# A change to a kernel

A Trainium2 kernel in Tile. Each change is traced through the code before it is run; then its result is given, and at the end why.

## The inputs

The reference program's inputs, by name, type and shape:

~~~text
L0_attn_x: float32 [16, 256, 128]
L0_attn_Wq: float32 [1024, 128]
L0_attn_Wk: float32 [256, 128]
L0_attn_Wv: float32 [256, 128]
L0_attn_Wo: float32 [128, 1024]
L0_attn_qA: float32 [8, 128]
L0_attn_qB: float32 [1024, 8]
L0_attn_kA: float32 [8, 128]
L0_attn_kB: float32 [256, 8]
L0_attn_vA: float32 [8, 128]
L0_attn_vB: float32 [256, 8]
L0_attn_oA: float32 [8, 1024]
L0_attn_oB: float32 [128, 8]
L0_ffn_router_w: float32 [8, 128]
L0_ffn_router_b: float32 [8]
L0_ffn_lang_w: float32 [4, 128]
L0_ffn_lang_b: float32 [4]
L0_ffn_w1: float32 [8, 128, 512]
L0_ffn_b1: float32 [8, 512]
L0_ffn_w2: float32 [8, 512, 128]
L0_ffn_b2: float32 [8, 128]
L1_attn_W_qkv: float32 [128, 384]
L1_attn_b_qkv: float32 [384]
L1_attn_W_out: float32 [128, 128]
L1_attn_b_out: float32 [128]
L1_ffn_gw: float32 [128, 32]
L1_ffn_gb: float32 [32]
L1_ffn_w1: float32 [32, 128, 64]
L1_ffn_b1: float32 [32, 64]
L1_ffn_w3: float32 [32, 128, 64]
L1_ffn_b3: float32 [32, 64]
L1_ffn_w2: float32 [32, 64, 128]
L1_ffn_b2: float32 [32, 128]
L1_ffn_sw1: float32 [128, 128]
L1_ffn_sb1: float32 [128]
L1_ffn_sw3: float32 [128, 128]
L1_ffn_sb3: float32 [128]
L1_ffn_sw2: float32 [128, 128]
L1_ffn_sb2: float32 [128]
~~~

## The kernel

This version passes the check below. Parts that the changes do not touch are left out, as marked.

~~~python
import math
from contextlib import ExitStack
import concourse.bass as bass
import concourse.tile as tile
from concourse import mybir
from concourse.ap import dram_disjoint_views
from concourse._compat import with_exitstack
F32 = mybir.dt.float32
F32R = mybir.dt.float32r
BF16 = mybir.dt.bfloat16
I32 = mybir.dt.int32
U32 = mybir.dt.uint32
AF = mybir.ActivationFunctionType
ALU = mybir.AluOpType
AX = mybir.AxisListType
PSUM = bass.MemoryType.PSUM
DRAM = bass.MemoryType.DRAM
SP = mybir.EngineType.SP
P = 128
NB = 16
NT = 32
T = NT * P
D = 128
EPS = 1e-5
HQ, HKV, HD = 16, 4, 64
E0, K0, F0, SL0 = 8, 2, 512, 256
# ... lines 27 to 30 left out
E1, K1, F1, SL1 = 32, 4, 64, 128
S1 = T * K1 // SL1 + E1
R1 = T + SL1
W1 = 4 * F1 + 1
def bc(ap, shape):
    return ap.to_broadcast(shape)
@with_exitstack
def mk_kernel(ctx, tc, a, out, stop=None):
    nc = tc.nc
    V, A, G, PE = nc.vector, nc.scalar, nc.gpsimd, nc.tensor
    const = ctx.enter_context(tc.tile_pool(name="const", bufs=1))
    ps = ctx.enter_context(tc.tile_pool(name="ps", bufs=2, space=PSUM))
    class _Small:
        pool = None
        def tile(self, *args, **kw):
            return self.pool.tile(*args, **kw)
    small = _Small()
    def small_pool(c, name):
        small.pool = c.enter_context(tc.tile_pool(name=name, bufs=3))
    def bank(tag, shape):
        t = ps.tile([P, 512], F32, tag=tag, name=tag)
        n = 1
        for s in shape:
            n *= s
        v = t[:, :n]
        if len(shape) == 2:
            v = v.rearrange("p (a b) -> p a b", a=shape[0])
        elif len(shape) == 3:
            v = v.rearrange("p (a b c) -> p a b c", a=shape[0], b=shape[1])
        return v
    def load(name, shape, src, eng=None, dt=F32):
        t = const.tile(shape, dt, name=name, tag=name)
        (eng or nc.sync).dma_start(t, src)
        return t
    ident = load("ident", [P, P], a["c_ident"])
    x_sb = const.tile([P, NT, D], F32, name="x_sb")
# ... lines 67 to 69 left out
    upper = const.tile([P, P], BF16, name="upper")
    ones = const.tile([P, P], BF16, name="ones")
    V.memset(ones, 1.0)
    half = const.tile([P, 8], F32, name="half")
# ... lines 74 to 76 left out
    zero = const.tile([P, SL0 // P * D], F32, name="zero")
    V.memset(zero, 0.0)
    def layer_norm(src, tag, pool):
        st = small.tile([P, 2, 6], F32, name="st")
        mv = small.tile([P, 2, 2], F32, name="mv")
        rs = small.tile([P, 2], F32, name="rs")
        h = pool.tile([P, 2, D], F32, name=tag, tag=tag)
        for i in range(2):
            V.bn_stats(st[:, i, :], src[:, i, :])
            V.bn_aggr(mv[:, i, :], st[:, i, :])
        G.tensor_scalar(rs, mv[:, :, 1], EPS, None, ALU.add)
        G.tensor_tensor(rs, rs, half[:, 0:2], ALU.pow)
        for i in range(2):
            V.tensor_scalar(h[:, i, :], src[:, i, :], mv[:, i, 0:1], rs[:, i : i + 1],
                            ALU.subtract, ALU.mult)
        return h
    def transpose2(h, tag):
        pt = bank(tag, [2, P])
        for i in range(2):
            PE.transpose(pt[:, i, :], h[:, i, :], ident)
        return pt
    def split_T(h, pool, tag):
        pt = transpose2(h, "m")
        hi = pool.tile([P, 2, P], F32R, name=tag + "h", tag=tag + "h")
        lo = pool.tile([P, 2, P], F32R, name=tag + "l", tag=tag + "l")
        A.copy(hi, pt)
        V.tensor_tensor(lo, pt, hi.bitcast(F32), ALU.subtract)
        return hi, lo
    def split(pool, w, shape, name):
        hi = pool.tile(shape, F32R, name=name + "_h", tag=name + "_h")
        lo = pool.tile(shape, F32R, name=name + "_l", tag=name + "_l")
        A.copy(hi, w)
        V.tensor_tensor(lo, w, hi.bitcast(F32), ALU.subtract)
        return hi, lo
    def route_common(Ek, Kk, ix, carry, tabs, b, h, views, sfx):
        pos_all, posf_all, ixf_all = tabs
        ixf = ixf_all[:, 2 * b : 2 * b + 2, :]
        V.tensor_copy(ixf, ix[:, :, 0:Kk])
        oh = small.tile([P, 2, Kk, Ek], F32, name="oh" + sfx)
        for i in range(2):
            V.tensor_tensor(oh[:, i], bc(iota[:, None, 0:Ek], [P, Kk, Ek]),
                            bc(ixf[:, i, :, None], [P, Kk, Ek]), ALU.is_equal)
        mk = small.tile([P, 2, Ek], BF16, name="mk" + sfx)
        if Kk == 2:
            V.tensor_tensor(mk, oh[:, :, 0, :], oh[:, :, 1, :], ALU.add)
        else:
            with nc.allow_low_precision("0/1 counts are exact in bfloat16"):
                V.tensor_reduce(mk, oh.rearrange("p i k e -> p i e k"), AX.X, ALU.add)
        rk = bank("m", [3, Ek])
        PE.matmul(rk[:, 0, :], upper, mk[:, 0, :], start=True, stop=True)
        PE.matmul(rk[:, 1, :], upper, mk[:, 1, :], start=True, stop=False)
        PE.matmul(rk[:, 1, :], ones, mk[:, 0, :], start=False, stop=True)
        PE.matmul(rk[:, 2, :], ones, mk[:, 0, :], start=True, stop=False)
        PE.matmul(rk[:, 2, :], ones, mk[:, 1, :], start=False, stop=True)
        pf = small.tile([P, 2, Ek], F32, name="pf" + sfx)
        V.tensor_tensor(pf, rk[:, 0:2, :], bc(carry[:, None, :], [P, 2, Ek]), ALU.add)
        V.tensor_tensor(carry, rk[:, 2, :], carry, ALU.add)
        pm = small.tile([P, 2, Kk, Ek], F32, name="pm" + sfx)
        for i in range(2):
            V.tensor_tensor(pm[:, i], oh[:, i], bc(pf[:, i, None, :], [P, Kk, Ek]), ALU.mult)
        pr = posf_all[:, 2 * b : 2 * b + 2, :]
        V.tensor_reduce(pr, pm, AX.X, ALU.add)
        V.tensor_copy(pos_all[:, 2 * b : 2 * b + 2, :], pr)
        for i in range(2):
            for k in range(Kk):
                n = (2 * b + i) * Kk + k
                G.indirect_dma_start(
                    out=views[n],
                    out_offset=bass.IndirectOffsetOnAxis(
                        ap=pos_all[:, 2 * b + i, k : k + 1], axis=0),
                    in_=h[:, i, :], in_offset=None)
    def slot_table(Ek, Rk, SLk, Sk, carry, basev, views, nv0, sfx):
        sh = int(math.log2(SLk))
        ng = (Sk + P - 1) // P
        cur = small.tile([1, Ek], I32, name="cur" + sfx)
        V.tensor_copy(cur, carry[0:1, :])
        _, tails = nc.values_load_multi_w_load_instructions(
            cur[0:1, :], engines=[SP], min_val=0, max_val=Ek * Rk - SLk,
            skip_runtime_bounds_check_because="counts are at most the token count")
# ... lines 156 to 159 left out
        cnt = small.tile([P, Ek], F32, name="cnt" + sfx)
        V.tensor_tensor(cnt, carry, basev, ALU.subtract)
        V.tensor_scalar(cnt, cnt, float(SLk - 1), None, ALU.add)
        ci = small.tile([P, Ek], I32, name="ci" + sfx)
        V.tensor_copy(ci, cnt)
        V.tensor_scalar(ci, ci, sh, None, ALU.arith_shift_right)
        nt = small.tile([P, Ek], F32, name="nt" + sfx)
        V.tensor_copy(nt, ci)
        cum = small.tile([P, Ek], F32, name="cum" + sfx)
        one = small.tile([P, Ek], F32, name="one" + sfx)
        V.memset(one, 1.0)
        V.tensor_tensor_scan(cum, one, nt, 0.0, ALU.mult, ALU.add)
        dl = small.tile([P, Ek], F32, name="dl" + sfx)
        V.tensor_tensor(dl, cum, nt, ALU.subtract)
        V.scalar_tensor_tensor(dl, dl, float(SLk), basev, ALU.mult, ALU.subtract)
        tab = small.tile([P, ng, 2], F32, name="tab" + sfx)
        cmp = small.tile([P, ng, Ek], F32, name="cmp" + sfx)
        prod = small.tile([P, ng, Ek], F32, name="prod" + sfx)
        ev = small.tile([P, ng], F32, name="ev" + sfx)
        jv = small.tile([P, ng], F32, name="jv" + sfx)
        va = small.tile([P, ng], F32, name="va" + sfx)
# ... lines 181 to 191 left out
        tp = bank("m", [ng, 128])
        for g in range(ng):
            PE.transpose(tp[0:2, g, :], tab[:, g, :], ident)
        ti = small.tile([2, ng * P], I32, name="ti" + sfx)
        V.tensor_copy(ti, tp[0:2].rearrange("p a b -> p (a b)"))
        t1 = small.tile([1, ng * P], I32, name="tr" + sfx)
        nc.sync.dma_start(t1, ti[1:2, :])
        return [ti[0:1, :], t1], dl
    def y_positions(Ek, Kk, tabs, dl, sfx):
        pos_all, posf_all, ixf_all = tabs
        CH = 256 // Ek
        for c in range(NT * Kk // CH):
            sl = lambda t: t.rearrange("p t k -> p (t k)")[:, c * CH : (c + 1) * CH]
            oh = small.tile([P, CH, Ek], F32, name="yo" + sfx)
            V.tensor_tensor(oh, bc(iota[:, None, 0:Ek], [P, CH, Ek]),
                            bc(sl(ixf_all)[:, :, None], [P, CH, Ek]), ALU.is_equal)
            V.tensor_tensor(oh, oh, bc(dl[:, None, :], [P, CH, Ek]), ALU.mult)
            ad = small.tile([P, CH], F32, name="ya" + sfx)
            V.tensor_reduce(ad, oh, AX.X, ALU.add)
            V.tensor_tensor(sl(pos_all), sl(posf_all), ad, ALU.add)
    def slot_regs(rows, s, n, lim):
        vals = []
        for r, t in enumerate(rows):
            _, v = nc.values_load_multi_w_load_instructions(
                t[0:1, s : s + n], engines=[SP], min_val=0, max_val=lim[r],
                skip_runtime_bounds_check_because="slot tables are bounded by construction")
            vals.append(v)
        return vals
    xb0 = nc.dram_tensor("xb0", [E0 * R0 + SL0, D], F32, kind="Internal").ap()
    yb0 = nc.dram_tensor("yb0", [S0 * SL0, D], F32, kind="Internal").ap()
    xv0 = dram_disjoint_views(xb0, NT * K0 + E0 + 1)
    base0 = load("base0", [P, E0], a["c_base0"])
    carry0 = load("carry0", [P, E0], a["c_base0"])
    pos0 = const.tile([P, NT, K0], I32, name="pos0")
    posf0 = const.tile([P, NT, K0], F32, name="posf0")
    ixf0 = const.tile([P, NT, K0], F32, name="ixf0")
    tabs0 = (pos0, posf0, ixf0)
    wgt0 = const.tile([P, NT, K0], F32, name="wgt0")
    nc.sync.dma_start(
        xv0[NT * K0 + E0][E0 * R0 : E0 * R0 + SL0, :].rearrange("(p i) d -> p (i d)", p=P), zero)
    with ExitStack() as c0:
        wp = c0.enter_context(tc.tile_pool(name="w0", bufs=1))
        wqh = wp.tile([P, HQ * HD], F32R, name="wqh")
        wql = wp.tile([P, HQ * HD], F32R, name="wql")
        wkvh = wp.tile([P, 512], F32R, name="wkvh")
        wkvl = wp.tile([P, 512], F32R, name="wkvl")
        wo = wp.tile([P, 8, D], F32, name="wo")
        with tc.tile_pool(name="prep", bufs=1) as pp:
            def lt(name, shape, src):
                t = pp.tile(shape, F32, name=name, tag=name)
                nc.sync.dma_start(t, src)
                return t
# ... lines 244 to 274 left out
        wk = c0.enter_context(tc.tile_pool(name="wk0", bufs=2))
        w3 = c0.enter_context(tc.tile_pool(name="wk03", bufs=3))
        small_pool(c0, "sm0")
        def ld(name, shape, src):
            t = wp.tile(shape, F32, name=name, tag=name)
            nc.sync.dma_start(t, src)
            return t
        cq = ld("cq", [P, 2, HD], a["c_cq"])
        sq = ld("sq", [P, 2, HD], a["c_sq"])
        ck = ld("ck", [P, 2, HD], a["c_ck"])
        sk = ld("sk", [P, 2, HD], a["c_sk"])
        rw = ld("rw", [P, 12], a["rw"])
        rb = ld("rb", [P, 12], a["rb"])
        rdd = [nc.dram_tensor(f"rdd{i}", [4, 256], F32, kind="Internal").ap() for i in range(4)]
        def rope(src, nh, ct, st, i):
            t1 = wk.tile([P, nh, HD], F32, name="t1", tag="t1")
            t2 = wk.tile([P, nh, HD], F32, name="t2", tag="t2")
            q = wk.tile([P, nh, HD], F32, name="qr", tag="qr")
            V.tensor_tensor(t1, src, bc(ct[:, i, None, :], [P, nh, HD]), ALU.mult)
            V.tensor_tensor(t2[:, :, 0:32], src[:, :, 32:64],
                            bc(st[:, i, None, 0:32], [P, nh, 32]), ALU.mult)
            V.tensor_tensor(t2[:, :, 32:64], src[:, :, 0:32],
                            bc(st[:, i, None, 32:64], [P, nh, 32]), ALU.mult)
            G.tensor_tensor(q, t1, t2, ALU.add)
            return q
        def proj(hi, lo, i, wh, wl, c0_, n):
            pq = bank("m", [n])
            cs = slice(c0_, c0_ + n)
            PE.matmul(pq, hi[:, i, :], wh[:, cs], start=True, stop=False)
            PE.matmul(pq, lo[:, i, :], wh[:, cs], start=False, stop=False)
            PE.matmul(pq, hi[:, i, :], wl[:, cs], start=False, stop=True)
            return pq
        def l0_qkv(b):
            h = layer_norm(x_sb[:, 2 * b : 2 * b + 2, :], "h", wk)
            hi, lo = split_T(h, wk, "hT")
            t1all = wk.tile([P, HQ, 256], F32R, name="T1", tag="T1")
            kht = wk.tile([P, HKV, 256], F32R, name="KH", tag="KH")
            klt = wk.tile([P, HKV, 256], F32R, name="KL", tag="KL")
            vt = wk.tile([P, 2, 256], F32, name="VT", tag="VT")
            ks = []
            for i in range(2):
                pk = proj(hi, lo, i, wkvh, wkvl, 0, 512)
                A.copy(vt[:, i, :], pk[:, 256:512])
                k = rope(pk[:, 0:256].rearrange("p (h d) -> p h d", h=HKV), HKV, ck, sk, i)
                kh = wk.tile([P, HKV, 2, HD], F32, name="kh", tag="kh")
                kl = wk.tile([P, HKV, 2, HD], F32, name="kl", tag="kl")
                kb_ = bc(k[:, :, None, :], [P, HKV, 2, HD])
                A.copy(kh.bitcast(F32R), kb_)
                G.tensor_tensor(kl, kb_, kh, ALU.subtract)
                ks.append((kh, kl))
            for src, dst in ((0, kht), (1, klt)):
                for c in range(2):
                    pt = bank("m", [2, 2, P])
                    for hh in range(2):
                        for i in range(2):
                            PE.transpose(pt[:, hh, i, :], ks[i][src][:, 2 * c + hh, :, :]
                                         .rearrange("p a b -> p (a b)"), ident)
                    A.copy(dst[:, 2 * c : 2 * c + 2, :], pt.rearrange("p a b c -> p a (b c)"))
            for c in range(2):
                qs = []
                for i in range(2):
                    pq = proj(hi, lo, i, wqh, wql, c * 512, 512)
                    q = rope(pq.rearrange("p (h d) -> p h d", h=8), 8, cq, sq, i)
                    qsp = wk.tile([P, 8, 2, HD], F32, name="qs", tag=f"qs{i}")
                    A.copy(qsp[:, :, 0, :].bitcast(F32R), q)
                    G.tensor_tensor(qsp[:, :, 1, :], q, qsp[:, :, 0, :], ALU.subtract)
                    qs.append(qsp)
                for d in range(4):
                    pt = bank("m", [2, 2, P])
                    for hh in range(2):
                        for i in range(2):
                            PE.transpose(pt[:, hh, i, :], qs[i][:, 2 * d + hh, :, :]
                                         .rearrange("p a b -> p (a b)"), ident)
                    h0 = 8 * c + 2 * d
                    A.copy(t1all[:, h0 : h0 + 2, :], pt.rearrange("p a b c -> p a (b c)"))
            return t1all, kht, klt, vt
        def l0_heads(b, t1all, kht, klt, vt):
            ao = wk.tile([P, 8, 256], F32, name="ao", tag="ao")
            for g in range(HKV):
                den = small.tile([P, 2, 4], F32, name="den")
                av = bank("av", [2, 256])
                for hh in range(4):
                    h = 4 * g + hh
                    sp = bank("s", [2, 256])
                    for i in range(2):
                        lh = t1all[:, h, i * P : (i + 1) * P]
                        PE.matmul(sp[:, i, :], lh, kht[:, g, :], start=True, stop=False)
                        PE.matmul(sp[:, i, :], lh, klt[:, g, :], start=False, stop=True)
                    nm = small.tile([P, 2], F32, name="nm")
                    V.tensor_reduce(nm, sp, AX.X, ALU.max, negate=True)
                    pr = w3.tile([P, 2, 256], F32, name="pr", tag="pr")
                    for i in range(2):
                        A.activation(pr[:, i, :], sp[:, i, :], AF.Exp, bias=nm[:, i : i + 1],
                                     accum_out=den[:, i, hh : hh + 1])
                    tp = bank("t", [2, 256])
                    for kt in range(2):
                        for i in range(2):
                            PE.transpose(tp[:, kt, i * P : (i + 1) * P],
                                         pr[:, i, kt * P : (kt + 1) * P], ident)
                    pt = w3.tile([P, 2, 256], F32, name="pt", tag="pt")
                    if hh % 2 == 0:
                        V.tensor_copy(pt, tp)
                    else:
                        A.copy(pt, tp)
                    s, j = 64 * (hh % 2), hh // 2
                    for kt in range(2):
                        PE.matmul(av[s : s + 64, j, :], vt[:, kt, g * HD : (g + 1) * HD],
                                  pt[:, kt, :], start=(kt == 0), stop=(kt == 1))
                rd = small.tile([P, 2, 4], F32, name="rd")
                V.reciprocal(rd, den)
                rt = bank("m", [256])
                for i in range(2):
                    PE.transpose(rt[0:4, i * P : (i + 1) * P], rd[:, i, :], ident)
                r4 = small.tile([4, 256], F32, name="r4")
                A.copy(r4, rt[0:4, :])
                dv = rdd[(b * HKV + g) % 4]
                nc.sync.dma_start(dv, r4)
                bcn = w3.tile([P, 2, 256], F32, name="bcn", tag="bcn")
                for s in range(2):
                    nc.sync.dma_start(bcn[64 * s : 64 * s + 64, :, :],
                                      bass.AP(dv.tensor, dv.offset + s * 256,
                                              [[0, 64], [512, 2], [1, 256]]))
                V.tensor_tensor(ao[:, 2 * g : 2 * g + 2, :], av, bcn, ALU.mult)
            return ao
        def l0_out(b, ao):
            po = bank("m", [2, D])
            for i in range(2):
                for j in range(8):
                    PE.matmul(po[:, i, :], ao[:, j, i * P : (i + 1) * P], wo[:, j, :],
                              start=(j == 0), stop=(j == 7))
            xb = x_sb[:, 2 * b : 2 * b + 2, :]
            V.tensor_tensor(xb, po, xb, ALU.add)
        def route0(b):
            h = layer_norm(x_sb[:, 2 * b : 2 * b + 2, :], "h2", w3)
            pt = transpose2(h, "m")
            hT = wk.tile([P, 2, P], F32, name="h2T", tag="h2T")
            A.copy(hT, pt)
            lg = bank("m", [2, 12])
            for i in range(2):
                PE.matmul(lg[:, i, :], hT[:, i, :], rw, start=True, stop=True)
            L = small.tile([P, 2, 12], F32, name="L")
            V.tensor_tensor(L, lg, bc(rb[:, None, :], [P, 2, 12]), ALU.add)
            m4 = small.tile([P, 2], F32, name="m4")
            V.tensor_reduce(m4, L[:, :, 8:12], AX.X, ALU.max, negate=True)
            e4 = small.tile([P, 2, 4], F32, name="e4")
            V.tensor_tensor(e4, L[:, :, 8:12], bc(m4[:, :, None], [P, 2, 4]), ALU.add)
            A.activation(e4, e4, AF.Exp)
            s4 = small.tile([P, 2], F32, name="s4")
            V.tensor_reduce(s4, e4, AX.X, ALU.add)
            V.reciprocal(s4, s4)
            lp5 = small.tile([P, 2, 5], F32, name="lp5")
            V.memset(lp5[:, :, 4:5], 0.0)
            V.tensor_tensor(lp5[:, :, 0:4], e4, bc(s4[:, :, None], [P, 2, 4]), ALU.mult)
            ew = small.tile([P, 2, 4], F32, name="ew")
            V.tensor_tensor(ew, lp5[:, :, 0:4], lp5[:, :, 1:5], ALU.add)
            L2 = small.tile([P, 2, 8], F32, name="L2")
            for q in range(2):
                V.scalar_tensor_tensor(L2[:, :, 4 * q : 4 * q + 4], ew, 0.1,
                                       L[:, :, 4 * q : 4 * q + 4], ALU.mult, ALU.add)
            m8 = small.tile([P, 2], F32, name="m8")
            V.tensor_reduce(m8, L2, AX.X, ALU.max, negate=True)
            e8 = small.tile([P, 2, 8], F32, name="e8")
            V.tensor_tensor(e8, L2, bc(m8[:, :, None], [P, 2, 8]), ALU.add)
            A.activation(e8, e8, AF.Exp)
            s8 = small.tile([P, 2], F32, name="s8")
            V.tensor_reduce(s8, e8, AX.X, ALU.add)
            V.reciprocal(s8, s8)
            V.tensor_tensor(e8, e8, bc(s8[:, :, None], [P, 2, 8]), ALU.mult)
            v8 = small.tile([P, 2, 8], F32, name="v8")
            ix = small.tile([P, 2, 8], U32, name="ix")
            for i in range(2):
                V.max(v8[:, i, :], e8[:, i, :])
                V.max_index(ix[:, i, :], v8[:, i, :], e8[:, i, :])
            sw = small.tile([P, 2], F32, name="sw")
            V.tensor_tensor(sw, v8[:, :, 0], v8[:, :, 1], ALU.add)
            V.reciprocal(sw, sw)
            V.tensor_tensor(wgt0[:, 2 * b : 2 * b + 2, :], v8[:, :, 0:2],
                            bc(sw[:, :, None], [P, 2, 2]), ALU.mult)
            route_common(E0, K0, ix, carry0, tabs0, b, h, xv0, "0")
        nxt = l0_qkv(0)
        for b in range(NB):
            cur = nxt
            if b + 1 < NB:
                nxt = l0_qkv(b + 1)
            ao = l0_heads(b, *cur)
            l0_out(b, ao)
            route0(b)
# ... lines 462 to 464 left out
    with ExitStack() as c0:
# ... lines 466 to 468 left out
        wr = c0.enter_context(tc.tile_pool(name="wr0", bufs=3))
        wk = c0.enter_context(tc.tile_pool(name="f0", bufs=2))
        GRP = 8
        for s in range(S0):
# ... lines 473 to 475 left out
            xg = wr.tile([P, 2, D], F32, name="xg")
            nc.sync.dma_start(xg, xb0[bass.ds(xr[j], SL0), :].rearrange("(p i) d -> p i d", p=P))
            wt = wr.tile([P, W0], F32, name="wt")
# ... lines 479 to 481 left out
            hT = wk.tile([P, 4, 256], F32, name="hTT")
# ... lines 483 to 499 left out
            yg = wr.tile([P, 2, D], F32, name="yg")
# ... lines 501 to 503 left out
    xb1 = nc.dram_tensor("xb1", [E1 * R1 + SL1, D], F32, kind="Internal").ap()
    yb1 = nc.dram_tensor("yb1", [S1 * SL1, D], F32, kind="Internal").ap()
    xv1 = dram_disjoint_views(xb1, NT * K1 + E1 + 1)
    base1 = load("base1", [P, E1], a["c_base1"])
    carry1 = load("carry1", [P, E1], a["c_base1"])
    pos1 = const.tile([P, NT, K1], I32, name="pos1")
    posf1 = const.tile([P, NT, K1], F32, name="posf1")
    ixf1 = const.tile([P, NT, K1], F32, name="ixf1")
    tabs1 = (pos1, posf1, ixf1)
    wgt1 = const.tile([P, NT, K1], F32, name="wgt1")
    const1 = ctx.enter_context(tc.tile_pool(name="const1", bufs=1))
    h4T = const1.tile([P, NB, 2, P], F32, name="h4T")
    nc.sync.dma_start(xv1[NT * K1 + E1][E1 * R1 : E1 * R1 + SL1, :], zero[:, 0:D])
    with ExitStack() as c1:
        wp = c1.enter_context(tc.tile_pool(name="w1", bufs=1))
        wk = c1.enter_context(tc.tile_pool(name="wk1", bufs=2))
        w3 = c1.enter_context(tc.tile_pool(name="wk13", bufs=3))
        small_pool(c1, "sm1")
        def ld(name, shape, src):
            t = wp.tile(shape, F32, name=name, tag=name)
            nc.sync.dma_start(t, src)
            return t
# ... lines 526 to 529 left out
        on1 = wp.tile([1, P], F32R, name="on1")
# ... lines 531 to 535 left out
        NBUF = 2
        QS, KS, VS = [], [], []
        for n in range(NBUF):
            for lst, nm_ in ((QS, "QS"), (KS, "KS"), (VS, "VS")):
                t = wp.tile([P, 2, H1, 32], F32, name=f"{nm_}{n}")
# ... lines 541 to 545 left out
        def stackT(src, tag):
            dst = wk.tile([P, 4, 256], F32R, name=tag, tag=tag)
            for c in range(2):
                pt = bank("m", [2, 2, P])
                for gg in range(2):
                    g = 2 * c + gg
                    for i in range(2):
                        PE.transpose(pt[:, gg, i, :], src[:, i, 4 * g : 4 * g + 4, :]
                                     .rearrange("p a b -> p (a b)"), ident)
                A.copy(dst[:, 2 * c : 2 * c + 2, :], pt.rearrange("p a b c -> p a (b c)"))
            return dst
        def l1_attn(b):
            qs, ks, vs = QS[b % NBUF], KS[b % NBUF], VS[b % NBUF]
            xb = x_sb[:, 2 * b : 2 * b + 2, :]
            for i in range(2):
                for k in range(K0):
                    yk = w3.tile([P, D], F32, name="yk", tag=f"yk{k}")
# ... lines 563 to 568 left out
            h = layer_norm(xb, "h3", wk)
# ... lines 570 to 588 left out
            nm = small.tile([P, 2, H1], F32, name="nm1")
# ... lines 590 to 602 left out
            avs = wk.tile([P, 4, 256], F32, name="avs")
            for g in range(4):
# ... lines 605 to 607 left out
                for j in range(4):
# ... lines 609 to 614 left out
                    pt = w3.tile([P, 2, 256], F32, name="pt1", tag=f"pt{j}")
# ... lines 616 to 623 left out
            o = wk.tile([P, 2, H1, D1], F32, name="o1")
            for i in range(2):
# ... lines 626 to 629 left out
                rd = small.tile([P, H1], F32, name="rd1")
# ... lines 631 to 636 left out
            oT = wk.tile([P, 2, P], F32, name="oT")
            A.copy(oT, pt)
            xo = wk.tile([P, 2, D], F32, name="xo")
# ... lines 640 to 644 left out
        def route1(b):
            h = layer_norm(x_sb[:, 2 * b : 2 * b + 2, :], "h4", w3)
            pt = transpose2(h, "m")
            hT = h4T[:, b]
            A.copy(hT, pt)
            lg = bank("m", [2, E1])
            for i in range(2):
                PE.matmul(lg[:, i, :], hT[:, i, :], gw, start=True, stop=True)
            L = small.tile([P, 2, E1], F32, name="L1")
            V.tensor_tensor(L, lg, bc(gb[:, None, :], [P, 2, E1]), ALU.add)
            m = small.tile([P, 2], F32, name="mm1")
            V.tensor_reduce(m, L, AX.X, ALU.max, negate=True)
            e = small.tile([P, 2, E1], F32, name="e1")
            V.tensor_tensor(e, L, bc(m[:, :, None], [P, 2, E1]), ALU.add)
            A.activation(e, e, AF.Exp)
            s = small.tile([P, 2], F32, name="s1")
            V.tensor_reduce(s, e, AX.X, ALU.add)
            V.reciprocal(s, s)
            sc = small.tile([P, 2, E1], F32, name="sc1")
            V.tensor_tensor(sc, e, bc(s[:, :, None], [P, 2, E1]), ALU.mult)
            s4 = sc.rearrange("p i (g c) -> p (i g) c", c=4)
            pa = small.tile([P, 16, 6], F32, name="pa1")
            V.tensor_tensor(pa[:, :, 0:2], s4[:, :, 0:2], s4[:, :, 2:4], ALU.add)
            V.tensor_tensor(pa[:, :, 2:5], s4[:, :, 0:3], s4[:, :, 1:4], ALU.add)
            V.tensor_tensor(pa[:, :, 5:6], s4[:, :, 0:1], s4[:, :, 3:4], ALU.add)
            gs = small.tile([P, 2, 8], F32, name="gs1")
            V.tensor_reduce(gs.rearrange("p i g -> p (i g)"), pa, AX.X, ALU.max)
            gv = small.tile([P, 2, 8], F32, name="gv1")
            gi = small.tile([P, 2, 8], U32, name="gi1")
            for i in range(2):
                V.max(gv[:, i, :], gs[:, i, :])
                V.max_index(gi[:, i, :], gv[:, i, :], gs[:, i, :])
            gf = small.tile([P, 2, 4], F32, name="gf1")
            V.tensor_copy(gf, gi[:, :, 0:4])
            gk = small.tile([P, 2, 8, 4], F32, name="gk1")
            for i in range(2):
                V.tensor_tensor(gk[:, i], bc(iota[:, 0:8, None], [P, 8, 4]),
                                bc(gf[:, i, None, :], [P, 8, 4]), ALU.is_equal)
            kp = small.tile([P, 2, 8], F32, name="kp1")
            V.tensor_reduce(kp, gk, AX.X, ALU.add)
            V.tensor_scalar(kp, kp, 2.0, -1.0, ALU.mult, ALU.add)
            ms = small.tile([P, 2, E1], F32, name="ms1")
            V.tensor_tensor(ms.rearrange("p i (g c) -> p (i g) c", c=4), s4,
                            bc(kp.rearrange("p i g -> p (i g)")[:, :, None], [P, 16, 4]), ALU.min)
            v8 = small.tile([P, 2, 8], F32, name="v81")
            ix = small.tile([P, 2, 8], U32, name="ix1")
            for i in range(2):
                V.max(v8[:, i, :], ms[:, i, :])
                V.max_index(ix[:, i, :], v8[:, i, :], ms[:, i, :])
            V.tensor_copy(wgt1[:, 2 * b : 2 * b + 2, :], v8[:, :, 0:4])
            route_common(E1, K1, ix, carry1, tabs1, b, h, xv1, "1")
# ... lines 696 to 701 left out
    with ExitStack() as c1:
# ... lines 703 to 705 left out
        wp = c1.enter_context(tc.tile_pool(name="ws", bufs=1))
        wr = c1.enter_context(tc.tile_pool(name="wr1", bufs=4))
        wk = c1.enter_context(tc.tile_pool(name="f1", bufs=3))
        def ld(name, shape, src):
            t = wp.tile(shape, F32, name=name, tag=name)
            nc.sync.dma_start(t, src)
            return t
# ... lines 713 to 718 left out
        NH = 4
        HH = []
        for n in range(NH):
            t = wp.tile([65, P], F32, name=f"HH{n}")
            V.memset(t, 1.0)
            HH.append(t)
        def shared(b):
# ... lines 726 to 729 left out
            s = wk.tile([P, 256], F32, name="ss")
            A.activation(s, pa[:, 0, :], AF.Silu, bias=sb1)
            gt = wk.tile([P, 256], F32, name="sg")
# ... lines 733 to 741 left out
        GRP = 8
        for s in range(S1):
# ... lines 744 to 746 left out
            xg = wr.tile([P, D], F32, name="xg1")
            nc.sync.dma_start(xg, xb1[bass.ds(xr[j], SL1), :])
            wt = wr.tile([P, W1], F32, name="wt1")
# ... lines 750 to 752 left out
            xT = wk.tile([P, P], F32, name="xT1")
# ... lines 754 to 756 left out
            sl = wk.tile([P, P], F32, name="sl")
# ... lines 758 to 763 left out
            yg = wr.tile([P, D], F32, name="yg1")
# ... lines 765 to 767 left out
        for t in range(NT):
            for k in range(K1):
                yk = wr.tile([P, D], F32, name="yk1", tag=f"yk1{k}")
# ... lines 771 to 783 left out
    pq = (np.arange(HQ)[:, None] * HD + perm[None, :]).reshape(-1)
    pk = (np.arange(HKV)[:, None] * HD + perm[None, :]).reshape(-1)
# ... lines 786 to 823 left out
    ct = np.concatenate([cos, cos], 1).reshape(2, P, HD).transpose(1, 0, 2)
    st = np.concatenate([-sin, sin], 1).reshape(2, P, HD).transpose(1, 0, 2)
# ... lines 826 to 837 left out
def kernel(**inputs):
# ... lines 839 to 844 left out
    for n, v in d.items():
        arrays[f"in_{n}_dram"] = v
        aps[n] = nc.dram_tensor(f"in_{n}_dram", v.shape, mybir.dt.from_np(v.dtype),
                                kind="ExternalInput").ap()
    out = nc.dram_tensor("out_0_dram", (T, D), F32, kind="ExternalOutput").ap()
# ... lines 850 to 854 left out
~~~

## The check

Each version is built for the chip and then run in the instruction-level simulator with its race detector on. The run must end, and the outputs must be finite and agree with the reference within bounds. A version can fail by a data race, a semaphore race, a deadlock, NaN or inf, wrong values, a read of memory that it has not written, or a refusal by the build. The simulator fills memory that was never written with NaN and refuses most reads of bytes that still belong to an earlier tile. Tile gives a tile its slot at its first write; tiles of one tag take their slots in the order in which the code first writes them, while other ready work may be reordered; a deadlock over slots is found when the kernel is built.

## Change 1, to the kernel above

~~~diff
--- before.py
+++ after.py
@@ -34,12 +34,25 @@
 W1 = 4 * F1 + 1
 def bc(ap, shape):
     return ap.to_broadcast(shape)
+class Plan:
+    def __init__(self):
+        self.acts = []
+    def at(self, t, fn, *args):
+        self.acts.append((t, len(self.acts), fn, args))
+    def steps(self, t, dt, gen, n):
+        for k in range(n - 1):
+            self.at(t + k * dt, next, gen, None)
+        self.at(t + (n - 1) * dt, lambda: list(gen))
+    def run(self):
+        for _, _, fn, args in sorted(self.acts, key=lambda z: z[:2]):
+            fn(*args)
 @with_exitstack
 def mk_kernel(ctx, tc, a, out, stop=None):
     nc = tc.nc
     V, A, G, PE = nc.vector, nc.scalar, nc.gpsimd, nc.tensor
     const = ctx.enter_context(tc.tile_pool(name="const", bufs=1))
-    ps = ctx.enter_context(tc.tile_pool(name="ps", bufs=2, space=PSUM))
+    ps = ctx.enter_context(tc.tile_pool(name="ps", bufs=6, space=PSUM))
+    psa = ctx.enter_context(tc.tile_pool(name="psa", bufs=2, space=PSUM))
     class _Small:
         pool = None
         def tile(self, *args, **kw):
@@ -48,7 +61,10 @@
     def small_pool(c, name):
         small.pool = c.enter_context(tc.tile_pool(name=name, bufs=3))
     def bank(tag, shape):
-        t = ps.tile([P, 512], F32, tag=tag, name=tag)
+        if tag == "av":
+            t = psa.tile([P, 512], F32, tag="av", name="av")
+        else:
+            t = ps.tile([P, 512], F32, tag="b", name="b")
         n = 1
         for s in shape:
             n *= s
@@ -76,16 +92,18 @@
     V.tensor_copy(upper, load("upf", [P, P], a["c_upper"]))
     zero = const.tile([P, SL0 // P * D], F32, name="zero")
     V.memset(zero, 0.0)
-    def layer_norm(src, tag, pool):
+    def ln_stats(src):
         st = small.tile([P, 2, 6], F32, name="st")
         mv = small.tile([P, 2, 2], F32, name="mv")
         rs = small.tile([P, 2], F32, name="rs")
-        h = pool.tile([P, 2, D], F32, name=tag, tag=tag)
         for i in range(2):
             V.bn_stats(st[:, i, :], src[:, i, :])
             V.bn_aggr(mv[:, i, :], st[:, i, :])
         G.tensor_scalar(rs, mv[:, :, 1], EPS, None, ALU.add)
         G.tensor_tensor(rs, rs, half[:, 0:2], ALU.pow)
+        return mv, rs
+    def ln_apply(src, mv, rs, tag, pool):
+        h = pool.tile([P, 2, D], F32, name=tag, tag=tag)
         for i in range(2):
             V.tensor_scalar(h[:, i, :], src[:, i, :], mv[:, i, 0:1], rs[:, i : i + 1],
                             ALU.subtract, ALU.mult)
@@ -122,12 +140,14 @@
         else:
             with nc.allow_low_precision("0/1 counts are exact in bfloat16"):
                 V.tensor_reduce(mk, oh.rearrange("p i k e -> p i e k"), AX.X, ALU.add)
+        yield
         rk = bank("m", [3, Ek])
         PE.matmul(rk[:, 0, :], upper, mk[:, 0, :], start=True, stop=True)
         PE.matmul(rk[:, 1, :], upper, mk[:, 1, :], start=True, stop=False)
         PE.matmul(rk[:, 1, :], ones, mk[:, 0, :], start=False, stop=True)
         PE.matmul(rk[:, 2, :], ones, mk[:, 0, :], start=True, stop=False)
         PE.matmul(rk[:, 2, :], ones, mk[:, 1, :], start=False, stop=True)
+        yield
         pf = small.tile([P, 2, Ek], F32, name="pf" + sfx)
         V.tensor_tensor(pf, rk[:, 0:2, :], bc(carry[:, None, :], [P, 2, Ek]), ALU.add)
         V.tensor_tensor(carry, rk[:, 2, :], carry, ALU.add)
@@ -139,6 +159,7 @@
         V.tensor_copy(pos_all[:, 2 * b : 2 * b + 2, :], pr)
         for i in range(2):
             for k in range(Kk):
+                yield
                 n = (2 * b + i) * Kk + k
                 G.indirect_dma_start(
                     out=views[n],
@@ -286,17 +307,16 @@
         rw = ld("rw", [P, 12], a["rw"])
         rb = ld("rb", [P, 12], a["rb"])
         rdd = [nc.dram_tensor(f"rdd{i}", [4, 256], F32, kind="Internal").ap() for i in range(4)]
-        def rope(src, nh, ct, st, i):
-            t1 = wk.tile([P, nh, HD], F32, name="t1", tag="t1")
-            t2 = wk.tile([P, nh, HD], F32, name="t2", tag="t2")
-            q = wk.tile([P, nh, HD], F32, name="qr", tag="qr")
+        pl = Plan()
+        def rope(src, nh, ct, st, i, key):
+            t1 = wk.tile([P, nh, HD], F32, name="t1", tag="t1" + key)
+            t2 = wk.tile([P, nh, HD], F32, name="t2", tag="t2" + key)
             V.tensor_tensor(t1, src, bc(ct[:, i, None, :], [P, nh, HD]), ALU.mult)
             V.tensor_tensor(t2[:, :, 0:32], src[:, :, 32:64],
                             bc(st[:, i, None, 0:32], [P, nh, 32]), ALU.mult)
             V.tensor_tensor(t2[:, :, 32:64], src[:, :, 0:32],
                             bc(st[:, i, None, 32:64], [P, nh, 32]), ALU.mult)
-            G.tensor_tensor(q, t1, t2, ALU.add)
-            return q
+            return t1, t2
         def proj(hi, lo, i, wh, wl, c0_, n):
             pq = bank("m", [n])
             cs = slice(c0_, c0_ + n)
@@ -304,87 +324,145 @@
             PE.matmul(pq, lo[:, i, :], wh[:, cs], start=False, stop=False)
             PE.matmul(pq, hi[:, i, :], wl[:, cs], start=False, stop=True)
             return pq
-        def l0_qkv(b):
-            h = layer_norm(x_sb[:, 2 * b : 2 * b + 2, :], "h", wk)
-            hi, lo = split_T(h, wk, "hT")
-            t1all = wk.tile([P, HQ, 256], F32R, name="T1", tag="T1")
-            kht = wk.tile([P, HKV, 256], F32R, name="KH", tag="KH")
-            klt = wk.tile([P, HKV, 256], F32R, name="KL", tag="KL")
-            vt = wk.tile([P, 2, 256], F32, name="VT", tag="VT")
-            ks = []
-            for i in range(2):
-                pk = proj(hi, lo, i, wkvh, wkvl, 0, 512)
-                A.copy(vt[:, i, :], pk[:, 256:512])
-                k = rope(pk[:, 0:256].rearrange("p (h d) -> p h d", h=HKV), HKV, ck, sk, i)
+        def plan_qkv(b):
+            t0 = HQ * b
+            r = {}
+            xb = x_sb[:, 2 * b : 2 * b + 2, :]
+            def stats():
+                r["mv"], r["rs"] = ln_stats(xb)
+            def norm():
+                r["h"] = ln_apply(xb, r["mv"], r["rs"], "h", wk)
+            def tr():
+                r["hi"], r["lo"] = split_T(r["h"], wk, "hT")
+                r["T1"] = wk.tile([P, HQ, 256], F32R, name="T1", tag="T1")
+                r["KH"] = wk.tile([P, HKV, 256], F32R, name="KH", tag="KH")
+                r["KL"] = wk.tile([P, HKV, 256], F32R, name="KL", tag="KL")
+                r["V"] = wk.tile([P, 2, 256], F32, name="VT", tag="VT")
+            pl.at(t0 - 18.6, stats)
+            pl.at(t0 - 17.6, norm)
+            pl.at(t0 - 17.1, tr)
+            def kv(i):
+                pk = proj(r["hi"], r["lo"], i, wkvh, wkvl, 0, 512)
+                A.copy(r["V"][:, i, :], pk[:, 256:512])
+                r["kt", i] = rope(pk[:, 0:256].rearrange("p (h d) -> p h d", h=HKV),
+                                  HKV, ck, sk, i, "k")
+            def kadd(i):
+                t1, t2 = r["kt", i]
+                G.tensor_tensor(t1, t1, t2, ALU.add)
                 kh = wk.tile([P, HKV, 2, HD], F32, name="kh", tag="kh")
+                r["k", 0, i] = kh
+            def khi(i):
+                kb_ = bc(r["kt", i][0][:, :, None, :], [P, HKV, 2, HD])
+                A.copy(r["k", 0, i].bitcast(F32R), kb_)
+            def klo(i):
+                kb_ = bc(r["kt", i][0][:, :, None, :], [P, HKV, 2, HD])
                 kl = wk.tile([P, HKV, 2, HD], F32, name="kl", tag="kl")
-                kb_ = bc(k[:, :, None, :], [P, HKV, 2, HD])
-                A.copy(kh.bitcast(F32R), kb_)
-                G.tensor_tensor(kl, kb_, kh, ALU.subtract)
-                ks.append((kh, kl))
-            for src, dst in ((0, kht), (1, klt)):
-                for c in range(2):
-                    pt = bank("m", [2, 2, P])
-                    for hh in range(2):
-                        for i in range(2):
-                            PE.transpose(pt[:, hh, i, :], ks[i][src][:, 2 * c + hh, :, :]
-                                         .rearrange("p a b -> p (a b)"), ident)
-                    A.copy(dst[:, 2 * c : 2 * c + 2, :], pt.rearrange("p a b c -> p a (b c)"))
-            for c in range(2):
-                qs = []
+                G.tensor_tensor(kl, kb_, r["k", 0, i], ALU.subtract)
+                r["k", 1, i] = kl
+            def ktr(w, c):
+                dst = r["KH"] if w == 0 else r["KL"]
+                pt = bank("m", [2, 2, P])
+                for hh in range(2):
+                    for i in range(2):
+                        PE.transpose(pt[:, hh, i, :], r["k", w, i][:, 2 * c + hh, :, :]
+                                     .rearrange("p a b -> p (a b)"), ident)
+                A.copy(dst[:, 2 * c : 2 * c + 2, :], pt.rearrange("p a b c -> p a (b c)"))
+            for i in range(2):
+                t = t0 - 15.6 + i
+                pl.at(t, kv, i)
+                pl.at(t + 0.8, kadd, i)
+                pl.at(t + 1.7, khi, i)
+                pl.at(t + 2.2, klo, i)
+            for n, (w, c) in enumerate(((0, 0), (0, 1), (1, 0), (1, 1))):
+                pl.at(t0 - 11.1 + n, ktr, w, c)
+            def q(c, i):
+                pq = proj(r["hi"], r["lo"], i, wqh, wql, c * 512, 512)
+                r["qt", i] = rope(pq.rearrange("p (h d) -> p h d", h=8), 8, cq, sq, i, f"q{i}")
+                r["q", i] = wk.tile([P, 8, 2, HD], F32, name="qs", tag=f"qs{i}")
+            def qadd(c, i):
+                t1, t2 = r["qt", i]
+                G.tensor_tensor(r["q", i][:, :, 0, :].bitcast(F32R), t1, t2, ALU.add)
+            def qsub(c, i):
+                t1, t2 = r["qt", i]
+                G.tensor_tensor(t1, t1, r["q", i][:, :, 0, :], ALU.subtract)
+            def qlo(c, i):
+                t1, t2 = r["qt", i]
+                G.tensor_tensor(r["q", i][:, :, 1, :], t1, t2, ALU.add)
+            def qtr(c, d):
+                pt = bank("m", [2, 2, P])
+                for hh in range(2):
+                    for i in range(2):
+                        PE.transpose(pt[:, hh, i, :], r["q", i][:, 2 * d + hh, :, :]
+                                     .rearrange("p a b -> p (a b)"), ident)
+                h0 = 8 * c + 2 * d
+                A.copy(r["T1"][:, h0 : h0 + 2, :], pt.rearrange("p a b c -> p a (b c)"))
+            for c, tq in ((0, -13.6), (1, -7.6)):
                 for i in range(2):
-                    pq = proj(hi, lo, i, wqh, wql, c * 512, 512)
-                    q = rope(pq.rearrange("p (h d) -> p h d", h=8), 8, cq, sq, i)
-                    qsp = wk.tile([P, 8, 2, HD], F32, name="qs", tag=f"qs{i}")
-                    A.copy(qsp[:, :, 0, :].bitcast(F32R), q)
-                    G.tensor_tensor(qsp[:, :, 1, :], q, qsp[:, :, 0, :], ALU.subtract)
-                    qs.append(qsp)
+                    t = t0 + tq + i
+                    pl.at(t, q, c, i)
+                    pl.at(t + 0.8, qadd, c, i)
+                    pl.at(t + 1.5, qsub, c, i)
+                    pl.at(t + 2.2, qlo, c, i)
                 for d in range(4):
-                    pt = bank("m", [2, 2, P])
-                    for hh in range(2):
-                        for i in range(2):
-                            PE.transpose(pt[:, hh, i, :], qs[i][:, 2 * d + hh, :, :]
-                                         .rearrange("p a b -> p (a b)"), ident)
-                    h0 = 8 * c + 2 * d
-                    A.copy(t1all[:, h0 : h0 + 2, :], pt.rearrange("p a b c -> p a (b c)"))
-            return t1all, kht, klt, vt
-        def l0_heads(b, t1all, kht, klt, vt):
-            ao = wk.tile([P, 8, 256], F32, name="ao", tag="ao")
-            for g in range(HKV):
-                den = small.tile([P, 2, 4], F32, name="den")
-                av = bank("av", [2, 256])
-                for hh in range(4):
-                    h = 4 * g + hh
-                    sp = bank("s", [2, 256])
+                    pl.at(t0 + tq + 4.0 + 0.5 * d, qtr, c, d)
+            return r
+        def plan_heads(b, r):
+            t0 = HQ * b
+            def sc(h):
+                if h == 0:
+                    r["ao"] = wk.tile([P, 8, 256], F32, name="ao", tag="ao")
+                g = h // 4
+                if h % 4 == 0:
+                    r["den", g] = small.tile([P, 2, 4], F32, name="den")
+                sp = bank("s", [2, 256])
+                for i in range(2):
+                    lh = r["T1"][:, h, i * P : (i + 1) * P]
+                    PE.matmul(sp[:, i, :], lh, r["KH"][:, g, :], start=True, stop=False)
+                    PE.matmul(sp[:, i, :], lh, r["KL"][:, g, :], start=False, stop=True)
+                r["s", h] = sp
+            def mx(h):
+                nm = small.tile([P, 2], F32, name="nm")
+                V.tensor_reduce(nm, r["s", h], AX.X, ALU.max, negate=True)
+                r["nm", h] = nm
+            def ex(h):
+                pr = w3.tile([P, 2, 256], F32, name="pr", tag="pr")
+                den = r["den", h // 4]
+                for i in range(2):
+                    A.activation(pr[:, i, :], r["s", h][:, i, :], AF.Exp,
+                                 bias=r["nm", h][:, i : i + 1],
+                                 accum_out=den[:, i, h % 4 : h % 4 + 1])
+                r["p", h] = pr
+            def trp(h):
+                tp = bank("t", [2, 256])
+                for kt in range(2):
                     for i in range(2):
-                        lh = t1all[:, h, i * P : (i + 1) * P]
-                        PE.matmul(sp[:, i, :], lh, kht[:, g, :], start=True, stop=False)
-                        PE.matmul(sp[:, i, :], lh, klt[:, g, :], start=False, stop=True)
-                    nm = small.tile([P, 2], F32, name="nm")
-                    V.tensor_reduce(nm, sp, AX.X, ALU.max, negate=True)
-                    pr = w3.tile([P, 2, 256], F32, name="pr", tag="pr")
-                    for i in range(2):
-                        A.activation(pr[:, i, :], sp[:, i, :], AF.Exp, bias=nm[:, i : i + 1],
-                                     accum_out=den[:, i, hh : hh + 1])
-                    tp = bank("t", [2, 256])
-                    for kt in range(2):
-                        for i in range(2):
-                            PE.transpose(tp[:, kt, i * P : (i + 1) * P],
-                                         pr[:, i, kt * P : (kt + 1) * P], ident)
-                    pt = w3.tile([P, 2, 256], F32, name="pt", tag="pt")
-                    if hh % 2 == 0:
-                        V.tensor_copy(pt, tp)
-                    else:
-                        A.copy(pt, tp)
-                    s, j = 64 * (hh % 2), hh // 2
-                    for kt in range(2):
-                        PE.matmul(av[s : s + 64, j, :], vt[:, kt, g * HD : (g + 1) * HD],
-                                  pt[:, kt, :], start=(kt == 0), stop=(kt == 1))
+                        PE.transpose(tp[:, kt, i * P : (i + 1) * P],
+                                     r["p", h][:, i, kt * P : (kt + 1) * P], ident)
+                r["tp", h] = tp
+            def cp(h):
+                pt = w3.tile([P, 2, 256], F32, name="pt", tag="pt", bufs=4)
+                if h % 2 == 0:
+                    V.tensor_copy(pt, r["tp", h])
+                else:
+                    A.copy(pt, r["tp", h])
+                r["pt", h] = pt
+            def avm(h):
+                g, j = h // 4, (h % 4) // 2
+                if j == 0:
+                    r["av", g] = bank("av", [2, 256])
+                for kt in range(2):
+                    for e in range(2):
+                        PE.matmul(r["av", g][64 * e : 64 * e + 64, j, :],
+                                  r["V"][:, kt, g * HD : (g + 1) * HD],
+                                  r["pt", h - 1 + e][:, kt, :], start=(kt == 0), stop=(kt == 1))
+            def rcp(g):
                 rd = small.tile([P, 2, 4], F32, name="rd")
-                V.reciprocal(rd, den)
+                V.reciprocal(rd, r["den", g])
+                r["rd", g] = rd
+            def rtr(g):
                 rt = bank("m", [256])
                 for i in range(2):
-                    PE.transpose(rt[0:4, i * P : (i + 1) * P], rd[:, i, :], ident)
+                    PE.transpose(rt[0:4, i * P : (i + 1) * P], r["rd", g][:, i, :], ident)
                 r4 = small.tile([4, 256], F32, name="r4")
                 A.copy(r4, rt[0:4, :])
                 dv = rdd[(b * HKV + g) % 4]
@@ -394,21 +472,47 @@
                     nc.sync.dma_start(bcn[64 * s : 64 * s + 64, :, :],
                                       bass.AP(dv.tensor, dv.offset + s * 256,
                                               [[0, 64], [512, 2], [1, 256]]))
-                V.tensor_tensor(ao[:, 2 * g : 2 * g + 2, :], av, bcn, ALU.mult)
-            return ao
-        def l0_out(b, ao):
-            po = bank("m", [2, D])
-            for i in range(2):
+                r["bcn", g] = bcn
+            def nrm(g):
+                V.tensor_tensor(r["ao"][:, 2 * g : 2 * g + 2, :], r["av", g], r["bcn", g],
+                                ALU.mult)
+            for h in range(HQ):
+                n = t0 + h
+                pl.at(n, sc, h)
+                pl.at(n + 0.45, mx, h)
+                pl.at(n + 0.9, ex, h)
+                pl.at(n + 2.2, trp, h)
+                pl.at(n + 2.5, cp, h)
+                if h % 2 == 1:
+                    pl.at(n + 3.7, avm, h)
+            for g in range(HKV):
+                n = t0 + 4 * g + 3
+                pl.at(n + 1.6, rcp, g)
+                pl.at(n + 2.3, rtr, g)
+                pl.at(n + 6.0, nrm, g)
+            def outp(i):
+                if i == 0:
+                    r["po"] = bank("m", [2, D])
                 for j in range(8):
-                    PE.matmul(po[:, i, :], ao[:, j, i * P : (i + 1) * P], wo[:, j, :],
+                    PE.matmul(r["po"][:, i, :], r["ao"][:, j, i * P : (i + 1) * P], wo[:, j, :],
                               start=(j == 0), stop=(j == 7))
+            def res():
+                xb = x_sb[:, 2 * b : 2 * b + 2, :]
+                V.tensor_tensor(xb, r["po"], xb, ALU.add)
+            pl.at(t0 + 21.6, outp, 0)
+            pl.at(t0 + 22.1, outp, 1)
+            pl.at(t0 + 22.6, res)
+            pl.steps(t0 + 23.6, 0.8, route0(b), 12)
+        def route0(b):
             xb = x_sb[:, 2 * b : 2 * b + 2, :]
-            V.tensor_tensor(xb, po, xb, ALU.add)
-        def route0(b):
-            h = layer_norm(x_sb[:, 2 * b : 2 * b + 2, :], "h2", w3)
+            mv, rs = ln_stats(xb)
+            yield
+            h = ln_apply(xb, mv, rs, "h2", w3)
+            yield
             pt = transpose2(h, "m")
             hT = wk.tile([P, 2, P], F32, name="h2T", tag="h2T")
             A.copy(hT, pt)
+            yield
             lg = bank("m", [2, 12])
             for i in range(2):
                 PE.matmul(lg[:, i, :], hT[:, i, :], rw, start=True, stop=True)
@@ -418,7 +522,9 @@
             V.tensor_reduce(m4, L[:, :, 8:12], AX.X, ALU.max, negate=True)
             e4 = small.tile([P, 2, 4], F32, name="e4")
             V.tensor_tensor(e4, L[:, :, 8:12], bc(m4[:, :, None], [P, 2, 4]), ALU.add)
+            yield
             A.activation(e4, e4, AF.Exp)
+            yield
             s4 = small.tile([P, 2], F32, name="s4")
             V.tensor_reduce(s4, e4, AX.X, ALU.add)
             V.reciprocal(s4, s4)
@@ -435,7 +541,9 @@
             V.tensor_reduce(m8, L2, AX.X, ALU.max, negate=True)
             e8 = small.tile([P, 2, 8], F32, name="e8")
             V.tensor_tensor(e8, L2, bc(m8[:, :, None], [P, 2, 8]), ALU.add)
+            yield
             A.activation(e8, e8, AF.Exp)
+            yield
             s8 = small.tile([P, 2], F32, name="s8")
             V.tensor_reduce(s8, e8, AX.X, ALU.add)
             V.reciprocal(s8, s8)
@@ -450,15 +558,11 @@
             V.reciprocal(sw, sw)
             V.tensor_tensor(wgt0[:, 2 * b : 2 * b + 2, :], v8[:, :, 0:2],
                             bc(sw[:, :, None], [P, 2, 2]), ALU.mult)
-            route_common(E0, K0, ix, carry0, tabs0, b, h, xv0, "0")
-        nxt = l0_qkv(0)
+            yield from route_common(E0, K0, ix, carry0, tabs0, b, h, xv0, "0")
         for b in range(NB):
-            cur = nxt
-            if b + 1 < NB:
-                nxt = l0_qkv(b + 1)
-            ao = l0_heads(b, *cur)
-            l0_out(b, ao)
-            route0(b)
+            plan_heads(b, plan_qkv(b))
+        with tc.manual_schedule():
+            pl.run()
         if stop == "a0":
             nc.sync.dma_start(out.rearrange("(t p) d -> p t d", p=P), x_sb)
             return
@@ -566,7 +670,8 @@
                             ap=pos0[:, 2 * b + i, k : k + 1], axis=0))
                     V.scalar_tensor_tensor(xb[:, i, :], yk, wgt0[:, 2 * b + i, k : k + 1],
                                            xb[:, i, :], ALU.mult, ALU.add)
-            h = layer_norm(xb, "h3", wk)
+            mv, rs = ln_stats(xb)
+            h = ln_apply(xb, mv, rs, "h3", wk)
             hi, lo = split_T(h, wk, "hT1")
             for i in range(2):
                 pq = bank("m", [384])
@@ -643,7 +748,9 @@
                 PE.matmul(po[:, i, :], oT[:, i, :], wout, start=True, stop=True)
             V.tensor_tensor(xb, po, xo, ALU.add)
         def route1(b):
-            h = layer_norm(x_sb[:, 2 * b : 2 * b + 2, :], "h4", w3)
+            xb = x_sb[:, 2 * b : 2 * b + 2, :]
+            mv, rs = ln_stats(xb)
+            h = ln_apply(xb, mv, rs, "h4", w3)
             pt = transpose2(h, "m")
             hT = h4T[:, b]
             A.copy(hT, pt)
@@ -692,7 +799,7 @@
                 V.max(v8[:, i, :], ms[:, i, :])
                 V.max_index(ix[:, i, :], v8[:, i, :], ms[:, i, :])
             V.tensor_copy(wgt1[:, 2 * b : 2 * b + 2, :], v8[:, :, 0:4])
-            route_common(E1, K1, ix, carry1, tabs1, b, h, xv1, "1")
+            list(route_common(E1, K1, ix, carry1, tabs1, b, h, xv1, "1"))
         for b in range(NB):
             l1_attn(b)
             route1(b)
~~~

### Trace

1. Hunks, in the diff's order:
   - `Plan`: host-side list of (time, index, fn), run in sorted order.
   - `ps` bufs 2 to 6, new `psa` bufs 2; `bank` folds every tag but "av" into "b".
   - `layer_norm` splits into `ln_stats` (st, mv, rs) and `ln_apply` (h).
   - `route_common` becomes a generator with yields around `rk` and before each scatter.
   - `rope` returns t1, t2 under keyed tags; `qr` is gone.
   - `plan_qkv` and `plan_heads` replace the l0 functions: tags h, hTh, hTl, T1, KH, KL, VT, kh, kl, qs0, qs1, den, nm, pr, pt (bufs=4), rd, r4, bcn, ao.
   - `route0` becomes a generator, run through `pl.steps(..., 12)`.
   - The driver plans all 16 blocks, then runs `pl.run()` under `tc.manual_schedule()`.
   - The layer-1 callers use the split norm and `list(route_common(...))`.

2. Does PSUM fit? Six "b" slots plus two "av" slots, each [P, 512] F32 = 2 KiB, make 8 banks. The Trainium skill gives 8 banks of 2 KiB per partition, so it fits exactly.

3. Can tag "b" run out in the planned order? sp lives from n to n+0.9, tp from n+2.2 to n+2.5, po from t0+21.6 to t0+22.6, and rk across one 0.8 step. The banks of `kv`, `q`, `ktr`, `qtr`, `rtr`, `split_T`, h2T's transpose and lg are read inside the action that writes them. The most at once is about one sp, one tp, one po, one rk and one transient: 5 of 6.

4. Does "av" run out? The first write is `avm(4g+1)` at t0+4g+4.7 and the last read is `nrm(g)` at t0+4g+9.0. The tile two later starts at t0+4g+12.7, after 9.0.

5. Does interleaving break accumulation in av? In `avm` the order is e=0 start, e=1 start, e=0 stop, e=1 stop, on partitions 0-63 and 64-127. By the Trainium skill's PSUM page a first matmul clears bits only in its bank and the quadrants it writes, and these quadrants are disjoint. At j=1 the start clears bits, not the finished j=0 data. po's i=0 group ends before its i=1 group starts, and work between them uses other banks.

6. Do the generators finish? `route0` has 7 yields, and `route_common` has 2 plus 4 for K0=2, so 13. `steps` makes 11 `next` calls, then `list(gen)` runs the remainder. The layer-1 `list(...)` drains all. No code is skipped.

7. Is every name written before its read? `r["kt", i]` is set at kv, before kadd (+0.8), khi (+1.7) and klo (+2.2). The last `klo` is at t0-12.4, and `ktr` starts at t0-11.1. For c=0, qlo of i=1 falls at t0-10.4 and qtr starts at t0-9.6. For `avm(h)`, pt h-1 and h are written at h+1.5 and h+2.5, before h+3.7. T1 is complete for heads 8-15 at t0-2.1. The bcn read follows at +6.0, after rtr at +2.3. All in order.

8. Short-lived tags: pr lives 1.3 units with 3 slots; pt at most 2.2 with 4 slots; den 3.7 at period 4 with 3 slots; bcn 3.7 with 3 slots; hTh and hTl run from t0-17.1 to t0-6.6 at period 16 with 2 slots; qs0 and qs1 about 5 at a spacing of at least 6. Each new first write falls after the read that frees its slot.

9. Tags of `wk` that span blocks, with bufs=2; the writer to test is block b+2, at t0+32 minus its lead.
   - T1: first write t0-9.6, last read `sc(15)` at t0+15. Block b+2 writes at t0+22.4, so it is clear.
   - KH: first write t0-11.1; b+2 writes at t0+20.9, after 15. KL: t0+22.9, also clear.
   - ao: first write t0+9.0, last read t0+22.1; b+2 at t0+41. Clear.
   - VT: the first write is `A.copy(r["V"][:, i, :], pk[:, 256:512])` in `kv(0)` at t0-15.6. The last read is in `avm(15)`, at n+3.7 = t0+18.7. Block b+2 writes at t0+32-15.6 = t0+16.4, before t0+18.7. This one overlaps.

10. Does something else give VT a third slot? The line is `r["V"] = wk.tile([P, 2, 256], F32, name="VT", tag="VT")`, with no bufs argument, unlike pt's `bufs=4`; `wk` is opened with `bufs=2`. Block 0 writes VT at -15.6, block 1 at 0.4, block 2 at 16.4. At 16.4 block 0 still has `avm(13)` at 16.7 and `avm(15)` at 18.7 to come, and block 1's reads run to 34.7. Neither slot can be released.

11. Could that wait merely be late? Block 2's VT copy is on the ScalarE queue at 16.4 and needs block 0's `avm(15)` on TensorE. That matmul reads pt of head 15, written by `cp(15)` at 17.5; 15 is odd, so the writer is `A.copy(pt, r["tp", h])`, on ScalarE too and later than 16.4. The Trainium skill describes the ScalarE queue as strict FIFO, so the earlier copy holds back the later one. The cycle is: VT copy, slot release, `avm(15)`, `cp(15)`, VT copy.

12. Could the scheduler lift `cp(15)` over the stalled copy? Ordinary scheduling lets other ready work pass a write that waits for a slot. Here `pl.run()` runs under `tc.manual_schedule()`, whose name and the timed plan say that the emitted order is the engine order. With that order kept, the cycle closes on every timing. The old code emitted `l0_qkv(b + 2)` after `l0_heads(b)`, so VT never needed three slots.

13. Remaining places: keyed rope tags and one more pt slot add some SBUF; the total cannot be formed from the printed lines. `psa` and the layer-1 callers keep the old data flow. GpSimd now writes only SBUF operands in `kadd`, `qadd`, `qsub` and `qlo`, so its lack of PSUM access is respected. `_layout` and parts of `l1_attn` and `slot_table` are left out and not guessed at.

14. Weighing: the one fault found is VT's third live tile in a two-slot tag, first met at planned time 16.4 and certain if manual order is kept. Since slots are assigned as the kernel is built, the cycle should be reported there, before any data is computed. The forecast is a deadlock; the residual doubt is whether manual scheduling holds the order strictly.

Verdict before the run: it deadlocks (chance of passing: 7 in 100).

### Result

The version deadlocked.

~~~text
DeadlockException: Deadlock detected!
Tile VT_860 (needed by I-897, InstTensorCopy from kernel.py::346) is waiting for a slot of tag 'VT' (without tag= or offset=, a tile's tag is its name) of pool 'wk0' (bufs=2); all of that tag's slots are held by VT_201, VT_378.
If the tiles on a line above must be live at the same time, raise bufs= for their tag or give some of them another tag.
  line 957, in kernel: with _tile.TileContext(nc) as tc:
~~~

## Trying a fix

Steps 9 to 12 found this fault: VT_201 and VT_378 are the tiles of blocks 0 and 1, and VT_860 is block 2's, refused in `wk0` with `bufs=2`. A repair must supply a third VT slot; no other printed tag's planned lifetime needs another.

~~~diff
--- before.py
+++ after.py
@@ -338,5 +338,5 @@
                 r["KH"] = wk.tile([P, HKV, 256], F32R, name="KH", tag="KH")
                 r["KL"] = wk.tile([P, HKV, 256], F32R, name="KL", tag="KL")
-                r["V"] = wk.tile([P, 2, 256], F32, name="VT", tag="VT")
+                r["V"] = wk.tile([P, 2, 256], F32, name="VT", tag="VT", bufs=3)
             pl.at(t0 - 18.6, stats)
             pl.at(t0 - 17.6, norm)
~~~

With three slots, block b+3 first writes VT at t0+32.4, well after the last read of block b at t0+18.7, so every reuse follows its release in the planned order. The third slot costs 2 KiB per partition, while the printed tiles of this phase come to roughly 190 KiB of about 208. The remaining risk is a fault in the left-out lines, such as the folded PSUM tag in layer 1. Chance of passing: 88 in 100.

The patched version passed the check.

The run confirms that a third VT slot removes the deadlock and that nothing behind it fails this check; the patched version was not run on a chip. The patch cures the fault and keeps the whole plan, giving up only 2 KiB per partition. "A repair must supply a third VT slot" is too strong: planning the first VT write more than 2.3 units later, with the actions that depend on it, could also serve.

## Why change 1 failed

Two rules about slots decide: as the check states, a tile takes its slot at its first write; and a slot is free again only after the last use of the tile that holds it. In a fixed order, that last use therefore has to be emitted before the write that needs the slot, unless it can run without that write and without the work held back behind it; here `avm(15)` could not, since it needs `cp(15)`, behind the VT copy on ScalarE. Before the change it was: `l0_qkv(b + 2)` was emitted after `l0_heads(b)`, so two slots sufficed.

On a chip. The build stops while the instructions are being ordered, so no program exists and nothing reaches a chip.

The trace in hindsight. The forecast was right. Step 9 decided it by comparing block b+2's first write with block b's last read, and step 10 held in finding no third slot. Step 12 rested partly on a guess, that `tc.manual_schedule()` keeps the emitted order, since its definition is not printed; the exception agrees with that reading. Step 11's path through `cp(15)` is one closing route; the message names only the slot wait. Step 3 counts one bank too many: `po` and `rk` are never live together in the plan, so at most four of the six slots are in use; its conclusion stands.

To carry over. When emitted order is replaced by a timed plan under manual scheduling, compare for each tag the last use of every tile with the first write of the tile that comes as many places later as the tag has slots. For evenly spaced tiles this compares the span from first write to last use with the slot count times the spacing; for VT, 34.3 exceeds 2 × 16 but not 3 × 16.
